# A change to a kernel

A Trainium2 kernel in raw Bass. Each change is traced through the code before it is run; then its result is given, and at the end why.

## The inputs

The reference program's inputs, by name, type and shape:

~~~text
x: float32 [32, 128, 128]
ctx_768: float32 [32, 128, 96]
mask_BxS_bk0: bool [32, 128]
L0_xattn_Wq: float32 [128, 128]
L0_xattn_Wkv: float32 [256, 96]
L0_ffn_router_w: float32 [128, 8]
L0_ffn_router_b: float32 [8]
L0_ffn_w1: float32 [8, 128, 256]
L0_ffn_b1: float32 [8, 256]
L0_ffn_w2: float32 [8, 256, 128]
L0_ffn_b2: float32 [8, 128]
L1_xattn_w_q: float32 [128, 1024]
L1_xattn_w_k: float32 [96, 1024]
L1_xattn_w_v: float32 [96, 1024]
L1_xattn_w_out: float32 [1024, 128]
L1_xattn_b_out: float32 [128]
L1_ffn_w_router: float32 [16, 128]
L1_ffn_gate_up_proj: float32 [16, 128, 512]
L1_ffn_down_proj: float32 [16, 256, 128]
L1_ffn_w_gate: float32 [256, 128]
L1_ffn_w_up: float32 [256, 128]
L1_ffn_w_down: float32 [128, 256]
~~~

## The kernel

This version passes the check below. Parts that the changes do not touch are left out, as marked.

~~~python
import numpy as np
import concourse.bass as bass
from concourse import mybir
from contextlib import ExitStack
F32 = mybir.dt.float32
BF16 = mybir.dt.bfloat16
I32 = mybir.dt.int32
U8 = mybir.dt.uint8
ALU = mybir.AluOpType
ACT = mybir.ActivationFunctionType
AX = mybir.AxisListType
NB = 32
P = 128
DM = 128
DC = 96
NH = 16
QH = 4
# ... lines 18 to 23 left out
E1, F1 = 16, 256
EPS = 1e-5
LAST = NB - 1
NQD = NB // QH
# ... lines 28 to 87 left out
def need(eng, sem, value):
    if isinstance(value, int) and value <= 0:
        return
    eng.wait_ge(sem, value)
def inside(b):
    return 0 <= b < NB
STEPS1 = range(-2, NB + 3)
def step_fills(b):
    if b < 0:
        order = [("q0", 0), ("q1", 0)] if b == -1 else []
    elif b == 0:
        order = [("q0", 1), ("q1", 1), ("q0", 2)]
    else:
        order = [("q1", b + 1), ("q0", b + 2), ("oT0", b - 1), ("oT1", b - 1), ("y", b - 1)]
    return [(name, n) for name, n in order if inside(n)]
def bank_for(name, n, b):
    if b >= LAST:
# ... lines 105 to 111 stand in the diff
    ns = (b + 2,) if b < 0 else (2, 3) if b == 0 else (b + 3,)
    return [n for n in ns if inside(n)]
FILL1, BANK_USES = {}, [0, 0, 0]
# ... lines 115 to 122 left out
MOVED1 = {b: b - STEPS1[0] for b in STEPS1}
# ... lines 124 to 130 left out
NT0, PER = E0 * CAP // (2 * P), CAP // (2 * P)
# ... lines 132 to 142 left out
NT1, TILES1 = NB + E1, NB + E1 - 1
# ... lines 144 to 147 left out
SCORE, ID = 2 * DM, 2 * DM + 1
XRING, YRING, XSEMS = 20, 8, 6
DEEP = 4
XPARTS = 4
XB = NB // XPARTS
EPARTS = 4
# ... lines 154 to 157 left out
def over_tiles0(body, drain=2):
    for t in range(NT0 + drain):
        body(t)
def within(t, n):
    return not isinstance(t, int) or 0 <= t < n
def build(nc, a, out):
    ctx = ExitStack()
    with ctx:
        def sb(name, shape, dt=F32):
            return ctx.enter_context(nc.sbuf_tensor(name, shape, dt))
        def sem(name):
            return ctx.enter_context(nc.semaphore(name))
        rows = sb("rows", [P, NB, W1])
# ... lines 171 to 204 left out
        with ExitStack() as front_only:
            def fsb(name, shape, dt=F32):
                return front_only.enter_context(nc.sbuf_tensor(name, shape, dt))
# ... lines 208 to 220 left out
            rdenf = fsb("rdenf", [P, QH, QH])
# ... lines 222 to 226 left out
        pl = [sb(f"pl{h}", [P, 2, QH, P], BF16) for h in range(2)]
        o1s = sb("o1s", [P, 2 * NH, D1])
# ... lines 229 to 235 stand in the diff
        wgu = sb("wgu", [DM, 2 * F1])
        wdn = sb("wdn", [P, 2, DM])
        tri = sb("tri", [P, P], BF16)
        ones = sb("ones", [P, P], BF16)
        rw = [sb("rw0", [DM, E0]), sb("rw1", [DM, E1])]
# ... lines 241 to 246 left out
        RT = [P, NB, E1]
        lg, wk, oh1, oh2, rk = [sb(n, RT) for n in ("lg", "wk", "oh1", "oh2", "rk")]
# ... lines 249 to 253 left out
        v1, v2, v3, v4 = [sb(n, [P, NB]) for n in ("v1", "v2", "v3", "v4")]
# ... lines 255 to 268 left out
        ntile, tcum, base1 = [sb(n, [P, E1]) for n in ("ntile", "tcum", "base1")]
# ... lines 270 to 279 left out
        sg1 = [kT[r // 2][:, 2 * (r % 2):2 * (r % 2) + 2, :] for r in range(DEEP)]
        xsT1 = [xsT[r // 2][:, r % 2, :] for r in range(DEEP)]
        hT1 = [hT[r // 2][:, :, (r % 2) * P:(r % 2 + 1) * P] for r in range(DEEP)]
# ... lines 283 to 288 left out
        xnFT = dn[:, :, :, :].rearrange("p e c d -> p (e c) d")
# ... lines 290 to 296 left out
        sf = ctx.enter_context(nc.psum_tensor("sf", [P, 4, 512], F32))
        mf = ctx.enter_context(nc.psum_tensor("mf", [P, 2, 512], F32))
        of = ctx.enter_context(nc.psum_tensor("of", [P, 512], F32))
        jf = ctx.enter_context(nc.psum_tensor("jf", [P, 512], F32))
        bank = [sf[:, n, :] for n in range(4)] + [mf[:, n, :] for n in range(2)] + [of[:, :]]
        cf0, cf = sf[:, 0, 0:P // 2].bitcast(BF16), mf[:, 0, 0:P // 2].bitcast(BF16)
# ... lines 303 to 308 stand in the diff
        masked, scored = sem("masked"), sem("scored")
        x_in = [sem(f"x_in{n}") for n in range(NQD)]
# ... lines 311 to 314 left out
        j_full, j_free, o_full, o_free = [sem(n) for n in ("j_full", "j_free", "o_full", "o_free")]
# ... lines 316 to 319 left out
        rdenf_done, xf_done = sem("rdenf_done"), sem("xf_done")
        vq_clear = sem("vq_clear")
        const_done = sem("const_done")
# ... lines 323 to 330 left out
        class Moe:
            def __init__(self, n):
# ... lines 333 to 339 left out
                self.y_evac = sem(f"y_evac_{n}")
# ... lines 341 to 349 left out
                self.sg_done = sem("sg_done")
                self.sh_done = sem("sh_done")
                self.sy_full = sem("sy_full")
                self.sy_done = sem("sy_done")
        M0, M1 = Moe(0), Moe(1)
        class Layer:
            def __init__(self):
                self.ctx_in = [sem(f"ctx_in{p}") for p in range(2)]
                self.pj_full = [sem(f"pj_full{n}") for n in range(3)]
                self.pj_free = [sem(f"pj_free{n}") for n in range(3)]
# ... lines 360 to 373 left out
            def free(self, eng, name, n):
                eng.wait_ge(self.pj_free[FILL1[name, n][0]], FILL1[name, n][1] + 1)
        L1 = Layer()
        NZERO = (-(-ZROW // (ZR * P)) + 1, -(-NT1 // ZR))
        with nc.Block() as block:
            NLATER, NEXPERTS, NWEIGHTS, NPADS = 16 * 10, 16 * 2 * EPARTS, 16 * 4, 16 * QH
# ... lines 380 to 483 left out
            def _(pool):
# ... lines 485 to 516 left out
                def rstd_second(n):
# ... lines 518 to 525 left out
                    nc.gpsimd.tensor_scalar(nb2[:, c], nb2[:, c], -1.0, None, ALU.mult).then_inc(root2, 1)
                def spread(b):
                    pool.wait_ge(j_free, J_USE["q", 0] + 1)
                    nc.gpsimd.tensor_tensor(qpadf[:, b, :, :], qTq[0][:, b * P:(b + 1) * P].unsqueeze(1).broadcast_to([P, QH, P]),
                                            hm4[:, :].unsqueeze(2).broadcast_to([P, QH, P]),
                                            ALU.mult).then_inc(qpadf_done, 1)
                    pool.wait_ge(qpadf_done, b + 1)
                    nc.gpsimd.tensor_copy(qpadfb[:, b, :, :], qpadf[:, b, :, :]).then_inc(qpadfb_done, 1)
                def scatter_front(r, b, k):
# ... lines 535 to 538 left out
                    nc.gpsimd.indirect_dma_start(
                        out=buf0[:, :], out_offset=bass.IndirectOffsetOnAxis(ap=slots0[:, k, b:b + 1], axis=0),
                        in_=xna0[:, b, :], in_offset=None, bounds_check=ZROW - 1, oob_is_err=False)\
                        .then_inc(M0.scattered, 16)
# ... lines 543 to 569 left out
                def fetch(t):
                    if t >= 4:
                        pool.wait_ge(e_used, 2 * (t - 3))
                    if t == 0 or t == QH:
                        for r in range(R0):
                            pool.wait_ge(M0.y_out[r], 16 * stores_of_tiles(r, NSOON if t == 0 else NT0))
                    for k in range(2):
                        rows_of, at = (eos, slots_soon[:, k, t:t + 1]) if t < QH else (eo0, slots0[:, k, t:t + 1])
                        nc.gpsimd.indirect_dma_start(
                            out=gb[t % 4 * 2 + k][:, :], out_offset=None, in_=rows_of[:, :],
                            in_offset=bass.IndirectOffsetOnAxis(ap=at, axis=0)).then_inc(e_in[t % 4][k], 16)
# ... lines 581 to 588 left out
                def attention():
# ... lines 590 to 597 left out
                    def bias(t):
                        pool.wait_ge(L1.xn_ready, t + 1)
                        nc.gpsimd.tensor_tensor(x[:, t, :], x[:, t, :], bo1[:, :], ALU.add).then_inc(L1.biased, 1)
                    def score(q):
                        c = slice(QH * q, QH * q + QH)
                        pool.wait_ge(sel_ready, NROUNDS + q + 1)
                        nc.gpsimd.tensor_tensor(v2[:, c], einv[:, :], v1[:, c], ALU.pow).then_inc(scored, 1)
# ... lines 605 to 610 left out
                    fetch(3)
                    bias(0)
                    bias(1)
                    root_before(2)
                    root_before(3)
# ... lines 616 to 623 stand in the diff
                        if inside(b + 3):
                            root_before(b + 3)
                        if inside(b - 2):
                            root_after(b - 2)
                        if b % QH == 0 and 0 <= b // QH - 2 < NQD - 1:
# ... lines 629 to 641 left out
                for b in range(NB):
                    if b == 0 or b == NSLOT:
                        pool.wait_ge(slots_ready, NROUNDS + 1 + b // NSLOT)
                    pool.wait_ge(M1.sy_done, b + 1)
# ... lines 646 to 649 left out
                for n in range(TILES1):
                    pool.wait_ge(M1.y_evac, n + 1)
# ... lines 652 to 655 left out
                for r in range(YRING):
                    pool.wait_ge(M1.y_out[r], 16 * len(range(r, TILES1, YRING)))
            @block.tensor
            def _(pe):
# ... lines 660 to 689 left out
                def scores(b):
# ... lines 691 to 697 left out
                    for c in range(QH):
                        rows = slice(32 * c, 32 * c + 32)
                        nc.tensor.matmul(sf[:, c, :], kTq[q % 2][rows, u * P:(u + 1) * P], qpadf[rows, s, :, :],
                                         start=True, stop=False)
                    if b == 0:
                        pe.wait_ge(selector_set, 2)
                    for j in range(QH):
                        for c in range(QH):
                            rows = slice(32 * c, 32 * c + QH)
# ... lines 707 to 710 left out
                def coarse(b, half):
# ... lines 712 to 721 left out
                    for j in range(QH):
                        for c in range(2):
                            rows = slice(64 * half + 32 * c, 64 * half + 32 * c + 32)
# ... lines 725 to 822 left out
                def fill(name, n):
# ... lines 824 to 843 left out
                    else:
                        pe.wait_ge(L1.moved_done, MOVED1[XMOVE[n]] + 1)
# ... lines 846 to 848 left out
                    last.then_inc(L1.pj_full[bk], 1)
                def keys(n):
# ... lines 851 to 856 stand in the diff
                    else:
                        pe.wait_ge(L1.v_free, 2 * n - 1)
                        pe.wait_ge(L1.moved_done, MOVED1[n - 2] + 1)
                    if n == 1:
                        L1.free(pe, "q0", 0)
                        L1.free(pe, "q1", 0)
                    for c in range(2):
                        for u in range(CB):
                            for i in range(QH):
                                rr = slice(32 * i, 32 * i + 32)
                                last = nc.tensor.matmul(banks[i][:, c * P:(c + 1) * P], wk1[rr, u, c * P:(c + 1) * P],
                                                        ctxT[n % 2][rr, u, :], start=(u == 0), stop=(u == CB - 1))
                    last.then_inc(L1.k_full, 1)
                def values_of(n):
                    pe.wait_ge(L1.ctx_in[n % 2], 16 * (n // 2 + 1))
# ... lines 872 to 878 stand in the diff
                        pe.wait_ge(L1.exp_done, 2 * n)
                        L1.free(pe, "oT0", n - 2)
                        if inside(n + 1):
                            L1.free(pe, "q0", n + 1)
# ... lines 883 to 888 left out
                def score_half(b, h):
                    p = b % 2
                    L1.free(pe, f"q{h}", b)
                    pe.wait_ge(L1.k_free, 2 * b + (1 + h if b >= 2 else 2))
                    if h == 0 and b >= 1:
                        pe.wait_ge(L1.v_free, 2 * b + 2)
                    need(pe, L1.exp_done, 2 * b + h)
                    for n in range(4):
                        for r in range(2):
                            rr = slice(D1 * r, D1 * r + D1)
                            nc.tensor.matmul(S1[:, r, n * P:(n + 1) * P], kT[p][rr, 4 * h + n, :], qT[p][rr, 4 * h + n, :],
                                             start=(n == 0), stop=False)
                    pe.wait_ge(L1.c_done, b + 1)
                    for n in range(4):
                        for r in range(2):
                            rr = slice(D1 * r, D1 * r + D1)
                            last = nc.tensor.matmul(S1[:, r, n * P:(n + 1) * P], sel1[rr, 4 * h + n, :], cT1[p][rr, :],
                                                    start=False, stop=(n == 3))
                            if n == 3:
                                last.then_inc(L1.s_full, 1)
                def coarse_half(b, h):
# ... lines 910 to 912 left out
                    if h == 0:
                        need(pe, L1.c_done, b)
                        pe.wait_ge(L1.moved_done, MOVED1[b - 2] + 1)
# ... lines 916 to 940 left out
                def turn(b):
                    if inside(b + 1):
                        pe.wait_ge(L1.max_done, 2 * (b + 2))
                        nc.tensor.transpose(cf, cmx1[(b + 1) % 2][:, :], identb[:, :]).then_inc(L1.c_full, 1)
                    need(pe, L1.moved_done, MOVED1[b])
                    for k, n in enumerate(moved_at(b)):
                        pe.wait_ge(L1.xn_ready, n + 1)
                        last = nc.tensor.transpose(M1p[:, 1, k * P:(k + 1) * P], xn[n % 2][:, :], ident[:, :])
                    if inside(b - 2):
                        pe.wait_ge(L1.xnF_ready, b - 1)
                        last = nc.tensor.transpose(M1p[:, 1, P:2 * P], rows[:, b - 2, 0:DM], ident[:, :])
                    if inside(b - 3):
                        last = nc.tensor.matmul(M1p[:, 1, 2 * P:2 * P + E1], xnFT[:, b - 3, :], rw[1][:, :],
                                                start=True, stop=True)
                    if ranked_at(b) is not None:
                        pe.wait_ge(sel_ready, NROUNDS + ranked_at(b) + 1)
                        last = rank_rows(M1p[:, 1, 2 * P + E1:2 * P + 5 * E1])
                    last.then_inc(L1.moved_full, 1)
                def attention():
                    turn(-2)
                    keys(0)
# ... lines 962 to 982 stand in the diff
                        coarse_half(b + 1, 0)
                        weigh(b - 1, 2)
                        fill("q1", b + 1)
                        if inside(b + 2):
                            fill("q0", b + 2)
# ... lines 988 to 996 left out
                        fill("y", b - 1)
                        if inside(b + 2):
                            keys(b + 2)
                def shared_gate(b):
                    if b == 0:
# ... lines 1002 to 1019 stand in the diff
                    score_half(LAST, 0)
                    weigh(LAST - 1, 2)
                    weigh(LAST - 1, 3)
                    score_half(LAST, 1)
                    fill("oT0", LAST - 1)
# ... lines 1025 to 1039 left out
                    shared_gate(3)
                    turn(LAST + 1)
                    shared_down(2)
                    turn(LAST + 2)
                    turn(LAST + 3)
# ... lines 1045 to 1054 stand in the diff
                warm(TAIL_WARM[3])
                pe.wait_ge(M0.scattered, 16 * 2 * NB)
                warm(LOAD_WARM)
                def last_ranks():
                    pe.wait_ge(sel_ready, NROUNDS + NQD)
# ... lines 1060 to 1062 left out
                    nc.tensor.matmul(jf[:, 0:E1], ones[:, :], selsum1[:, :], start=False, stop=True).then_inc(rank_ready, 1)
                def body(t):
                    q = t % 2
                    if t < NT0:
                        pe.wait_ge(M0.xs_in[t % R0], 16 * (t // R0 + 1))
# ... lines 1068 to 1070 left out
                        last.then_inc(M0.xt_full, 1)
                    if within(t - 1, NT0):
                        e = expert_of_tile(t - 1)
                        if t == 1:
                            pe.wait_ge(M0.w_in, 64)
                        pe.wait_ge(M0.xt_evac, t)
# ... lines 1077 to 1081 left out
                        last.then_inc(M0.h_full, 1)
                    if within(t - 2, NT0):
                        e = expert_of_tile(t - 2)
                        pe.wait_ge(M0.h_done, t - 1)
                        need(pe, M0.y_evac, t - 3)
                        for h in range(2):
                            for f in range(2):
                                last = nc.tensor.matmul(st_bank[q][:, h * DM:(h + 1) * DM],
                                                        hT[q][:, f, h * P:(h + 1) * P], w2r[:, e, f, :],
# ... lines 1091 to 1099 stand in the diff
                warm(SCATTER_WARM)
                pe.wait_ge(M1.scattered, 16 * NB)
                warm(LOAD_WARM)
                expert = [[pe.alloc_register(f"expert{k}{u}") for u in range(4)] for k in range(3)]
# ... lines 1104 to 1110 stand in the diff
                        pe.wait_ge(M1.scaled, t + 1)
                        need(pe, M1.xt_evac, t - 1)
                        nc.tensor.transpose(pj_bank[t % 2][:, 0:P], xs1[t % XRING][:, 0:DM], ident[:, :]).then_inc(M1.xt_full, 1)
                    if within(t - 2, TILES1):
                        n = t - 2
                        pe.wait_ge(M1.staged, n + 1)
                        pe.wait_ge(M1.xt_evac, n + 1)
                        need(pe, M1.h_done, n - DEEP + 1)
                        for c in range(4):
# ... lines 1120 to 1127 stand in the diff
                        for f in range(2):
                            last = nc.tensor.matmul(y_bank[n % 2], hT1[n % DEEP][:, f, :],
                                                    dn[:, bass.ds(e, 1), f, :].squeeze(1),
# ... lines 1131 to 1133 left out
            def _(act):
                for dst, name, done in ((wk0, "wk0", kv_loaded), (mask8, "mask", mask_loaded), (ident, "ident", ident_loaded),
                                        (wv0, "wv0", kv_loaded), (wq0, "wq0", q_loaded), (hm4, "hm4", q_loaded)):
                    act.dma_start(dst[(slice(None),) * len(dst.shape)], a[name]).then_inc(done, 16)
# ... lines 1138 to 1175 left out
                def front():
                    for b in STEPS:
# ... lines 1178 to 1182 left out
                        if "lg" in due:
                            n = due["lg"]
                            act.wait_ge(o_full, O_USE["lg", n] + 1)
                            nc.scalar.copy(lg0[:, n * QH:(n + 1) * QH, :].rearrange("p u e -> p (u e)"),
                                           of[:, 0:QH * E0]).then_inc(o_free, 1)
                        if within_batches(b):
                            exponential_front(b, 1)
                        if within_batches(b - 1):
# ... lines 1191 to 1193 left out
                            nc.scalar.copy(oE[(b - 1) % 2][:, :], of[:, :]).then_inc(o_free, 1)
# ... lines 1195 to 1200 left out
                        if "rT" in due:
                            act.wait_ge(o_full, O_USE["rT", due["rT"]] + 1)
                            nc.scalar.copy(xrTq[:, :], of[:, :]).then_inc(o_free, 1)
# ... lines 1204 to 1241 left out
                def exponential(b, h):
                    act.wait_ge(L1.s_full, 4 * b + 2 * h + 2)
                    if b >= 1:
                        act.wait_ge(L1.pl_done, 4 * (b - 1) + 2 * h + 2)
                    nc.scalar.activation(pT[h][:, :, :, :].rearrange("p r c n -> p r (c n)"), S1, ACT.Exp, scale=D1 ** -0.5)\
                        .then_inc(L1.exp_done, 1)
                def turn(b):
                    if inside(b + 1):
                        act.wait_ge(L1.c_full, b + 2)
                        nc.scalar.copy(cT1[(b + 1) % 2][:, :], cf).then_inc(L1.c_done, 1)
                    act.wait_ge(L1.moved_full, MOVED1[b] + 1)
                    if ranked_at(b) is not None:
                        nc.scalar.copy(rkq1[:, :, :].rearrange("p b e -> p (b e)"), M1p[:, 1, 2 * P + E1:2 * P + 5 * E1])
                    if inside(b - 3):
                        nc.scalar.copy(lg[:, b - 3, :], M1p[:, 1, 2 * P:2 * P + E1]).then_inc(L1.lg_done, 1)
                    ns = moved_at(b)
                    if b == 0:
                        nc.scalar.copy(xrn[0][:, :], M1p[:, 1, 0:P])
                        nc.scalar.copy(xrn[1][:, :], M1p[:, 1, P:2 * P]).then_inc(L1.moved_done, 1)
                    else:
                        if ns:
                            last = nc.scalar.copy(xrn[ns[0] % 2][:, :], M1p[:, 1, 0:P])
                        if inside(b - 2):
                            last = nc.scalar.copy(xnFT[:, b - 2, :], M1p[:, 1, P:2 * P])
                        if ns or inside(b - 2):
                            last.then_inc(L1.moved_done, 1)
                def attention():
                    turn(-2)
                    take_keys(0)
                    take("q0", 0)
                    take("q1", 0)
                    take_keys(1)
# ... lines 1274 to 1284 stand in the diff
                        exponential(b, 0)
                        take("q1", b + 1)
                        if inside(b + 2):
                            take("q0", b + 2)
# ... lines 1289 to 1292 left out
                        turn(b)
                        if inside(b + 2):
                            take_keys(b + 2)
# ... lines 1296 to 1303 stand in the diff
                    nc.scalar.activation(table[:, :], mhalf[:, 0:1], ACT.Silu)
                    take("oT0", LAST - 1)
                    take("oT1", LAST - 1)
                    shared_gate(0)
                    turn(LAST)
# ... lines 1309 to 1320 left out
                nc.scalar.activation(v4[:, :], v3[:, :], ACT.Exp).then_inc(odds_done, 1)
                nc.scalar.activation(table[:, :], mhalf[:, 0:1], ACT.Gelu)
                def body(t):
                    q = t % 2
                    if t == 0:
                        act.wait_ge(M0.w_in, 64)
                    if t < NT0:
                        act.wait_ge(M0.xt_full, t + 1)
                        need(act, M0.h_full, t - 1)
                        nc.scalar.copy(xsT[q][:, :, :], pj_bank[q][:, 0:2 * P]).then_inc(M0.xt_evac, 1)
                    if within(t - 1, NT0):
                        e = expert_of_tile(t - 1)
                        act.wait_ge(M0.h_full, t)
# ... lines 1334 to 1337 left out
                        last.then_inc(M0.h_done, 1)
# ... lines 1339 to 1345 left out
                def stage_weights(t):
# ... lines 1347 to 1350 left out
                    nc.scalar.copy(stage[t % DEEP], gu[:, bass.ds(e, 1), :].squeeze(1)).then_inc(M1.staged, 1)
                stage_weights(0)
                stage_weights(1)
                for t in range(TILES1 + 2):
                    if t < TILES1:
                        act.wait_ge(M1.xt_full, t + 1)
                        need(act, M1.h_full, t - DEEP + 1)
                        nc.scalar.copy(xsT1[t % DEEP], pj_bank[t % 2][:, 0:P]).then_inc(M1.xt_evac, 1)
                    if within(t - 2, TILES1):
# ... lines 1360 to 1362 left out
                        nc.scalar.activation(sg1[n % DEEP], g_bank[n % DEEP][:, 0:2 * P].rearrange("p (c n) -> p c n", c=2),
                                             ACT.Silu).then_inc(M1.h_act, 1)
# ... lines 1365 to 1367 left out
            def _(dve):
# ... lines 1369 to 1387 left out
                def link(ins):
                    chain[0] += 1
                    ins.then_inc(rt, 1)
                    dve.wait_ge(rt, chain[0])
                def pick(src, best, oh, nb):
                    tt = nc.vector.tensor_tensor
# ... lines 1394 to 1416 left out
                def choose_slots(r):
                    bs = round_batches(r)
                    nb, c, tt = len(bs), slice(bs[0], bs[-1] + 1), nc.vector.tensor_tensor
# ... lines 1420 to 1435 left out
                def count_chosen(r):
                    nb, tt = len(round_batches(r)), nc.vector.tensor_tensor
# ... lines 1438 to 1505 left out
                def evacuate(b, g):
                    dve.wait_ge(L1.pv_full, 4 * b + g + 1)
                    ov = of[:, 0:QH * (D1 + 1)].rearrange("p (h d) -> p h d", d=D1 + 1)
                    nc.vector.reciprocal(rden[:, :], ov[:, :, D1]).then_inc(L1.rden_done, 1)
                    dve.wait_ge(L1.rden_done, 4 * b + g + 1)
                    nc.vector.tensor_tensor(o1[b % 2][:, QH * g:QH * (g + 1), :], ov[:, :, 0:D1],
                                            rden[:, :].unsqueeze(2).broadcast_to([P, QH, D1]), ALU.mult)\
                        .then_inc(L1.pv_free, 1)
# ... lines 1514 to 1518 left out
                def half_max(b, h):
                    dve.wait_ge(L1.m_full, 2 * b + h + 1)
                    need(dve, L1.c_full, b - 1)
                    nc.vector.reduce_max(cmx1[b % 2][:, :].rearrange("p (r k) -> p r k", r=2)[:, :, 4 * h:4 * h + 4],
                                         M1p[:, :, :].rearrange("p r (c k) -> p r c k", c=4), AX.X).then_inc(L1.max_done, 1)
                def low_values(n):
                    for k, u in enumerate((2, 0)):
                        hi, lo = [va1[n % 2][part][:, 4 * u:4 * u + 8, 0:D1].rearrange("p (b h) d -> p b h d", b=2)
                                  for part in range(2)]
                        dve.wait_ge(L1.vh_done, 2 * n + k + 1)
                        nc.vector.tensor_tensor(lo, sf[:, u:u + 2, 0:UC].rearrange("p b (h d) -> p b h d", d=D1), hi,
                                                ALU.subtract).then_inc(L1.v_free, 1)
# ... lines 1531 to 1537 left out
                def combine(t):
                    for k in range(2):
                        dve.wait_ge(e_in[t % 4][k], 16 * (t // 4 + 1))
                        need(dve, e_used, 2 * t + k)
                        nc.vector.scalar_tensor_tensor(x[:, t, :], gb[t % 4 * 2 + k][:, :], wt[k][:, t:t + 1],
                                                       x[:, t, :], ALU.mult, ALU.add).then_inc(e_used, 1)
                def stats_before(t):
                    dve.wait_ge(e_used, 2 * t + 2)
                    nc.vector.bn_stats(stA[t % 2][:, :], x[:, t, :]).then_inc(L1.stA_done, 1)
                def aggregate_before(t):
# ... lines 1548 to 1550 left out
                    nc.vector.tensor_scalar(veA[:, t:t + 1], mvA[:, t, 1:2], EPS, None, ALU.add).then_inc(L1.veA_done, 1)
                def normal_before(t):
                    dve.wait_ge(L1.rsA_done, t + 1)
                    if t >= 2:
                        dve.wait_ge(L1.moved_full, MOVED1[XMOVE[t - 2]] + 1)
                    nc.vector.tensor_scalar(xn[t % 2][:, :], x[:, t, :], mvA[:, t, 0:1], rsA[:, t:t + 1],
                                            ALU.subtract, ALU.mult).then_inc(L1.xn_ready, 1)
# ... lines 1558 to 1560 left out
                def aggregate_after(n):
# ... lines 1562 to 1564 left out
                    nc.vector.tensor_scalar(veF[:, n:n + 1], mvF[:, n, 1:2], EPS, None, ALU.add).then_inc(L1.veF_done, 1)
                def normal_after(n):
                    dve.wait_ge(L1.rsF_done, n + 1)
                    nc.vector.tensor_scalar(rows[:, n, 0:DM], x[:, n, :], mvF[:, n, 0:1], rstd[:, n:n + 1],
                                            ALU.subtract, ALU.mult).then_inc(L1.xnF_ready, 1)
                def choose_expert(q):
                    tt, c, w = nc.vector.tensor_tensor, slice(QH * q, QH * q + QH), wk[:, 0:QH, :]
                    rv = rev[:, :].unsqueeze(1).broadcast_to([P, QH, E1])
                    dve.wait_ge(L1.lg_done, QH * q + QH)
# ... lines 1574 to 1578 left out
                    nc.vector.tensor_scalar(selq1[:, :, :], oh1[:, c, :], 1.0, None, ALU.mult).then_inc(sel_ready, 1)
                def keep_ranks(q):
                    tt, c = nc.vector.tensor_tensor, slice(QH * q, QH * q + QH)
                    dve.wait_ge(L1.lg_done, QH * q + 6)
# ... lines 1583 to 1587 left out
                def add_output(n):
                    L1.full(dve, "y", n)
                    dve.wait_ge(L1.biased, n + 1)
                    nc.vector.tensor_tensor(x[:, n, :], x[:, n, :], J1[L1.bank_of("y", n)][:, 0:DM], ALU.add)\
                        .then_inc(L1.pj_free[L1.bank_of("y", n)], 1)
                def attention():
# ... lines 1594 to 1597 left out
                    other_keys(1)
                    normal_before(2)
                    high_half(0, 0)
# ... lines 1601 to 1615 stand in the diff
                        evacuate(b - 1, 2)
                        high_half(b, 0)
                        if inside(b + 4):
                            stats_before(b + 4)
# ... lines 1620 to 1635 left out
                        if inside(b + 5):
                            combine(b + 5)
                        if inside(b + 4):
                            normal_before(b + 4)
                        if b == 3:
# ... lines 1641 to 1653 stand in the diff
                    evacuate(LAST - 1, 3)
                    high_half(LAST, 1)
                    normal_after(LAST - 2)
                    evacuate(LAST, 0)
# ... lines 1658 to 1672 left out
                    aggregate_after(LAST)
                    product(3)
# ... lines 1675 to 1680 stand in the diff
                    expert_slots()
                    for b in range(6, NB):
# ... lines 1683 to 1687 left out
                def slots_of(bs):
                    tt, n = nc.vector.tensor_tensor, len(bs)
# ... lines 1690 to 1716 stand in the diff
                                                 tcum[0:1, :].unsqueeze(1).broadcast_to([1, NT1, E1]), ALU.is_ge))
                    link(nc.vector.reduce_sum(tef[:, :], tile_past, AX.X))
                    nc.vector.tensor_scalar(tei[:, :], tef[:, :], float(E1 - 1), None, ALU.min).then_inc(slots_ready, 1)
                tt, ts = nc.vector.tensor_tensor, nc.vector.tensor_scalar
                dve.wait_ge(slots_ready, NROUNDS)
                tt(v3[:, :], v2[:, :], v1[:, :], ALU.subtract).then_inc(odds_done, 1)
# ... lines 1723 to 1726 left out
                nc.vector.scalar_tensor_tensor(sel1[:, :, :], ident[:, 0:NCH].unsqueeze(2).broadcast_to([P, NCH, P]), -1.0,
                                               ident[:, D1:D1 + NCH].unsqueeze(2).broadcast_to([P, NCH, P]),
                                               ALU.mult, ALU.subtract).then_inc(selector_set, 1)
                dve.wait_ge(M0.w_in, 64)
                def body(t):
                    if within(t - 2, NT0):
                        n = t - 2
                        dve.wait_ge(M0.y_full, n + 1)
                        need(dve, M0.y_out[n % R0], 16 * stores_of_tiles(n % R0, n))
                        nc.vector.tensor_tensor(ysb[n % R0][:, :, :],
                                                st_bank[n % 2][:, 0:2 * DM].rearrange("p (h d) -> p h d", h=2),
                                                b2r[:, expert_of_tile(n), :].unsqueeze(1).broadcast_to([P, 2, DM]), ALU.add)\
                            .then_inc(M0.y_evac, 1)
# ... lines 1740 to 1748 left out
                def scale(t):
                    dve.wait_ge(M1.xs_in[t % XSEMS], 16 * (t // XSEMS + 1))
# ... lines 1751 to 1757 stand in the diff
                        n = t - 2
                        dve.wait_ge(M1.h_act, n + 1)
                        need(dve, M1.y_full, n - DEEP + 1)
# ... lines 1761 to 1768 stand in the diff
                        nc.vector.tensor_tensor(ysb1[n % YRING], y_bank[n % 2], xs1[n % XRING][:, DM:2 * DM], ALU.add)\
                            .then_inc(M1.y_evac, 1)
# ... lines 1771 to 1828 left out
~~~

## The check

Each version is built for the chip and then run in the instruction-level simulator with its race detector on. The run must end, and the outputs must be finite and agree with the reference within bounds. A version can fail by a data race, a semaphore race, a deadlock, NaN or inf, wrong values, a read of memory that it has not written, or a refusal by the build. The simulator fills memory that was never written with NaN and refuses most reads of bytes that still belong to an earlier tile. The race detector takes semaphore waits and drains, with what follows from them, as order. Queue order serves between TensorE's matmuls and transposes, except in the row-tile case below; on another engine it does not order a compute instruction's write after an earlier compute instruction's read, whatever the distance. It also counts as data races, when nothing orders them, two engines on one PSUM bank and 32-partition quadrant, reads included; two matmuls from different row tiles of one tiling mode into one bank and quadrant; and two Pool instructions in which different Q7 cores both read or both write the same 16 partitions, the cores being counted from each operand's start partition. A wait on an engine's compute instruction covers its earlier compute instructions. Most reads of SBUF or PSUM bytes last written under another tensor's name are refused, padding included.

## Change 1, to the kernel above

~~~diff
--- before.py
+++ after.py
@@ -105,7 +105,7 @@
         return {"oT0": 0, "oT1": 2, "y": 0}[name]
     if (name, n) == ("q0", 2):
         return 2
-    if name == "q1" and n < 2:
+    if name == "q1" and n < 1:
         return 1
     return {"q0": 0, "q1": 2, "oT0": 1, "oT1": 2, "y": 2}[name]
 def moved_at(b):
@@ -229,7 +229,7 @@
         o1 = [o1s[:, p * NH:(p + 1) * NH, :] for p in range(2)]
         oT = sb("oT", [P, NCH, P])
         hT = [sb(f"hT{p}", [P, 2, 2 * P]) for p in range(2)]
-        sg = [sb(f"sg{p}", [P, 2, P]) for p in range(2)]
+        spare = sb("spare", [P, 2, 2 * P])
         xsT = [sb(f"xsT{p}", [DM, 2, P]) for p in range(2)]
         gb = [sb(f"gb{r}", [P, DM]) for r in range(RING)]
         hid = [sb(f"hid{p}", [P, F1]) for p in range(2)]
@@ -303,6 +303,10 @@
         S1, M1p, J1 = sf[:, 0:2, :], mf, [sf[:, 2, :], sf[:, 3, :], jf[:, :]]
         s_bank, st_bank, pj_bank = bank[0:2], bank[2:4], bank[4:6]
         g_bank, y_bank = bank[0:4], (of[:, 0:DM], jf[:, 0:DM])
+        def shared_bank(b):
+            return bank[b % 2] if b < 4 else bank[(0, 1, 4, 5)[b % 4]]
+        def down_bank(b):
+            return bank[2 if b >= 4 and b % 2 == 0 else 3][:, 0:DM]
         kv_loaded, ident_loaded, mask_loaded, q_loaded = [sem(n) for n in ("kv_loaded", "ident_loaded", "mask_loaded", "q_loaded")]
         later_loaded, experts_loaded, weights_loaded = sem("later_loaded"), sem("experts_loaded"), sem("weights_loaded")
         ones_set, selector_set = sem("ones_set"), sem("selector_set")
@@ -616,8 +620,8 @@
                     fetch(4)
                     fetch(5)
                     low_halves(0, 0)
+                    fetch(6)
                     bias(2)
-                    fetch(6)
                     low_halves(0, 1)
                     bias(3)
                     for b in range(1, STEPS1[-1] + 1):
@@ -851,6 +855,10 @@
                     banks = [mf[:, 0, :], mf[:, 1, :], sf[:, 2, :], sf[:, 3, :]]
                     if n < 2:
                         banks = [sf[:, 2 * n, :], sf[:, 2 * n + 1, :], of, jf]
+                    if n == 0:
+                        pe.wait_ge(M0.y_evac, NT0)
+                        pe.wait_ge(selector_set, 3)
+                        pe.wait_ge(weights_loaded, NWEIGHTS)
                     pe.wait_ge(L1.ctx_in[n % 2], 16 * (n // 2 + 1))
                     if n < 2:
                         need(pe, L1.k_free, 2 * n)
@@ -872,7 +880,6 @@
                     if n == 0:
                         pe.wait_ge(L1.exp_done, 2)
                         L1.free(pe, "q0", 1)
-                        L1.free(pe, "q1", 1)
                     elif n == 1:
                         pe.wait_ge(L1.v_free, 2)
                     else:
@@ -962,21 +969,21 @@
                     fill("q0", 0)
                     fill("q1", 0)
                     coarse_half(0, 0)
+                    keys(1)
                     coarse_half(0, 1)
-                    keys(1)
                     turn(-1)
                     score_half(0, 0)
                     fill("q0", 1)
+                    score_half(0, 1)
                     fill("q1", 1)
-                    score_half(0, 1)
                     coarse_half(1, 0)
                     values_of(0)
                     coarse_half(1, 1)
                     values_of(1)
+                    turn(0)
                     weigh(0, 0)
-                    turn(0)
+                    fill("q0", 2)
                     weigh(0, 1)
-                    fill("q0", 2)
                     keys(2)
                     for b in range(1, LAST):
                         score_half(b, 0)
@@ -1002,18 +1009,23 @@
                         pe.wait_ge(M1.w_in, 32)
                         pe.wait_ge(L1.exp_done, 2 * NB)
                     pe.wait_ge(L1.moved_done, MOVED1[b + 2] + 1)
-                    need(pe, M1.sh_done, b - 1)
+                    if b == 6:
+                        pe.wait_ge(L1.lg_done, NB)
+                        pe.wait_ge(L1.moved_done, MOVED1[LAST + 2] + 1)
+                    need(pe, M1.sh_done, b - 1 if b < 6 else b - 3)
                     for c in range(4):
-                        last = nc.tensor.matmul(s_bank[b % 2][:, c * P:(c + 1) * P], wgu[:, c * P:(c + 1) * P], xnFT[:, b, :],
+                        last = nc.tensor.matmul(shared_bank(b)[:, c * P:(c + 1) * P], wgu[:, c * P:(c + 1) * P], xnFT[:, b, :],
                                                 start=True, stop=True)
                     last.then_inc(M1.g_full, 1)
                 def shared_down(b):
                     if b == 0:
                         pe.wait_ge(L1.pj_free[1], BANK_USES[1])
+                    if b == 4:
+                        pe.wait_ge(L1.pj_free[0], BANK_USES[0])
                     pe.wait_ge(M1.sh_done, b + 1)
-                    need(pe, M1.sy_done, b)
+                    need(pe, M1.sy_done, b if b < 4 else b - 1)
                     for c in range(2):
-                        last = nc.tensor.matmul(st_bank[1][:, 0:DM], hT[b % 2][:, c, 0:P], wdn[:, c, :], start=(c == 0),
+                        last = nc.tensor.matmul(down_bank(b), hT1[b % DEEP][:, c, :], wdn[:, c, :], start=(c == 0),
                                                 stop=(c == 1))
                     last.then_inc(M1.sy_full, 1)
                 def drain():
@@ -1045,10 +1057,11 @@
                     shared_gate(4)
                     shared_down(3)
                     last_ranks()
-                    for b in range(6, NB + 2):
-                        if inside(b - 1):
-                            shared_gate(b - 1)
-                        shared_down(b - 2)
+                    for b in range(5, NB + 2):
+                        if inside(b):
+                            shared_gate(b)
+                        if b >= 6:
+                            shared_down(b - 2)
                 front()
                 pe.wait_ge(const_done, 15)
                 pe.wait_ge(slots_ready, NROUNDS)
@@ -1091,9 +1104,6 @@
                                                         start=(f == 0), stop=(f == 1))
                         last.then_inc(M0.y_full, 1)
                 over_tiles0(body)
-                pe.wait_ge(M0.y_evac, NT0)
-                pe.wait_ge(selector_set, 3)
-                pe.wait_ge(weights_loaded, NWEIGHTS)
                 attention()
                 drain()
                 pe.wait_ge(slots_ready, NROUNDS + 3)
@@ -1104,7 +1114,7 @@
                 def expert_of(t):
                     return pe.snap(expert[t // 4 % 3][t % 4], min_val=0, max_val=E1 - 1)
                 pe.wait_ge(M1.sy_done, NB)
-                for t in range(TILES1 + 4):
+                for t in range(TILES1 + 5):
                     if t < TILES1:
                         if t % 4 == 0:
                             pe.load(expert[t // 4 % 3], tei[0:1, t:t + 4])
@@ -1120,8 +1130,8 @@
                             last = nc.tensor.matmul(g_bank[n % DEEP][:, c * P:(c + 1) * P], stage[n % DEEP][:, c * P:(c + 1) * P],
                                                     xsT1[n % DEEP], start=True, stop=True)
                         last.then_inc(M1.h_full, 1)
-                    if within(t - 4, TILES1):
-                        n = t - 4
+                    if within(t - 5, TILES1):
+                        n = t - 5
                         e = expert_of(n)
                         pe.wait_ge(M1.h_done, n + 1)
                         need(pe, M1.y_evac, n - 1)
@@ -1274,11 +1284,11 @@
                     turn(-1)
                     exponential(0, 0)
                     take("q0", 1)
+                    exponential(0, 1)
                     take("q1", 1)
-                    exponential(0, 1)
                     take_values(0)
+                    turn(0)
                     take_values(1)
-                    turn(0)
                     take("q0", 2)
                     take_keys(2)
                     for b in range(1, LAST):
@@ -1296,8 +1306,9 @@
                 front()
                 def shared_gate(b):
                     act.wait_ge(M1.g_full, b + 1)
-                    need(act, M1.sh_done, b - 1)
-                    nc.scalar.activation(sg[b % 2][:, :, :], s_bank[b % 2][:, 0:2 * P], ACT.Silu).then_inc(M1.sg_done, 1)
+                    need(act, M1.sh_done, b - DEEP + 1)
+                    nc.scalar.activation(sg1[b % DEEP], shared_bank(b)[:, 0:2 * P].rearrange("p (c n) -> p c n", c=2),
+                                         ACT.Silu).then_inc(M1.sg_done, 1)
                 def drain():
                     exponential(LAST, 0)
                     exponential(LAST, 1)
@@ -1601,15 +1612,15 @@
                     normal_before(3)
                     half_max(1, 0)
                     high_half(0, 1)
+                    combine(4)
+                    stats_before(4)
                     low_values(0)
                     half_max(1, 1)
-                    low_values(1)
-                    evacuate(0, 0)
-                    combine(4)
-                    stats_before(4)
-                    evacuate(0, 1)
                     aggregate_before(4)
                     combine(5)
+                    evacuate(0, 0)
+                    low_values(1)
+                    evacuate(0, 1)
                     normal_before(4)
                     for b in range(1, LAST):
                         half_max(b + 1, 0)
@@ -1641,13 +1652,13 @@
                             nc.vector.tensor_copy(rows[:, :, ID].bitcast(I32), ids[:, :])
                 def product(b):
                     dve.wait_ge(M1.sg_done, b + 1)
-                    need(dve, M1.sy_full, b - 1)
-                    nc.vector.tensor_tensor(hT[b % 2][:, :, 0:P], sg[b % 2][:, :, :],
-                                            s_bank[b % 2][:, 2 * P:4 * P].rearrange("p (c n) -> p c n", c=2),
+                    need(dve, M1.sy_full, b - DEEP + 1)
+                    nc.vector.tensor_tensor(hT1[b % DEEP], sg1[b % DEEP],
+                                            shared_bank(b)[:, 2 * P:4 * P].rearrange("p (c n) -> p c n", c=2),
                                             ALU.mult).then_inc(M1.sh_done, 1)
                 def add_shared(b):
                     dve.wait_ge(M1.sy_full, b + 1)
-                    nc.vector.tensor_tensor(x[:, b, :], x[:, b, :], st_bank[1][:, 0:DM], ALU.add).then_inc(M1.sy_done, 1)
+                    nc.vector.tensor_tensor(x[:, b, :], x[:, b, :], down_bank(b), ALU.add).then_inc(M1.sy_done, 1)
                 def drain():
                     evacuate(LAST - 1, 2)
                     high_half(LAST, 0)
@@ -1675,6 +1686,7 @@
                     normal_after(LAST)
                     add_shared(2)
                     keep_ranks(NQD - 2)
+                    scores_of(0, NQD - 1)
                     choose_expert(NQD - 1)
                     product(4)
                     add_shared(3)
@@ -1690,27 +1702,29 @@
                     c = slice(bs[0], bs[-1] + 1)
                     link(tt(wk[:, 0:n, :], oh1[:, c, :], base1[:, :].unsqueeze(1).broadcast_to([P, n, E1]), ALU.mult))
                     link(nc.vector.reduce_sum(v4[:, c], wk[:, 0:n, :], AX.X))
-                    link(tt(v4[:, c], v4[:, c], v3[:, c], ALU.add))
+                    link(nc.vector.scalar_tensor_tensor(v4[:, c], v4[:, c], float(P), v3[:, c], ALU.mult, ALU.add))
                     nc.vector.tensor_scalar(slot[2][:, c], v4[:, c], 0.0, None, ALU.add).then_inc(slots_ready, 1)
+                def scores_of(q0, q1):
+                    c = slice(QH * q0, QH * q1)
+                    dve.wait_ge(scored, q1)
+                    link(nc.vector.tensor_scalar(v2[:, c], v2[:, c], 1.0, None, ALU.add))
+                    link(nc.vector.reciprocal(rows[:, c, SCORE], v2[:, c]))
                 def expert_slots():
                     tt, ts = nc.vector.tensor_tensor, nc.vector.tensor_scalar
                     c = slice(NB - QH, NB)
                     dve.wait_ge(rank_ready, 1)
-                    link(tt(wk[:, 0:QH, :], of[:, 0:QH * E1].rearrange("p (b e) -> p b e", e=E1), oh1[:, c, :], ALU.mult))
-                    link(nc.vector.reduce_sum(v3[:, c], wk[:, 0:QH, :], AX.X))
                     full = oh2[:, :, :].rearrange("p b e -> p (b e)").rearrange("p (e b) -> p e b", e=E1)
                     link(tt(full, jf[:, 0:E1].unsqueeze(2).broadcast_to([P, E1, NB]),
                             k128[:, :].unsqueeze(1).broadcast_to([P, E1, NB]), ALU.is_gt))
                     link(nc.vector.reduce_sum(ntile[:, :], full, AX.X))
                     link(nc.vector.tensor_tensor_scan(tcum[:, :], unit[:, :], ntile[:, :], 0.0, ALU.mult, ALU.add))
                     link(tt(base1[:, :], tcum[:, :], ntile[:, :], ALU.subtract))
-                    link(ts(base1[:, :], base1[:, :], float(P), None, ALU.mult))
-                    dve.wait_ge(scored, NQD)
-                    link(ts(v2[:, :], v2[:, :], 1.0, None, ALU.add))
-                    link(nc.vector.reciprocal(rows[:, :, SCORE], v2[:, :]))
                     slots_of(range(NSLOT))
                     product(5)
                     add_shared(4)
+                    link(tt(wk[:, 0:QH, :], of[:, 0:QH * E1].rearrange("p (b e) -> p b e", e=E1), oh1[:, c, :], ALU.mult))
+                    link(nc.vector.reduce_sum(v3[:, c], wk[:, 0:QH, :], AX.X))
+                    scores_of(NQD - 1, NQD)
                     slots_of(range(NSLOT, NB))
                 def tile_experts():
                     link(nc.vector.tensor_tensor(tile_past, tiota[:, :].unsqueeze(2).broadcast_to([1, NT1, E1]),
@@ -1751,7 +1765,7 @@
                     nc.vector.tensor_scalar(xs1[t % XRING][:, 0:DM], xs1[t % XRING][:, 0:DM],
                                             xs1[t % XRING][:, SCORE:SCORE + 1], None, ALU.mult).then_inc(M1.scaled, 1)
                 scale(0)
-                for t in range(TILES1 + 4):
+                for t in range(TILES1 + 5):
                     if t + 1 < TILES1:
                         scale(t + 1)
                     if within(t - 2, TILES1):
@@ -1761,8 +1775,8 @@
                         nc.vector.tensor_tensor(hT1[n % DEEP], sg1[n % DEEP],
                                                 g_bank[n % DEEP][:, 2 * P:4 * P].rearrange("p (c n) -> p c n", c=2),
                                                 ALU.mult).then_inc(M1.h_done, 1)
-                    if within(t - 4, TILES1):
-                        n = t - 4
+                    if within(t - 5, TILES1):
+                        n = t - 5
                         dve.wait_ge(M1.y_full, n + 1)
                         if n >= YRING:
                             dve.wait_ge(M1.y_out[n % YRING], 16 * (n // YRING))
~~~

### Trace

1. Hunks in order.
 - `bank_for`: `("q1", 1)` moves from bank 1 (`sf[:, 3, :]`) to bank 2 (`jf`).
 - SBUF: `sg` becomes `spare`, the same bytes.
 - `shared_bank`, `down_bank`: new bank choices.
 - Pool: `fetch(6)` before `bias(2)`.
 - `keys(0)` takes over three waits that stood before `attention()`.
 - `values_of(0)` drops the wait on q1,1.
 - PE prologue reordered: `keys(1)`, `score_half(0, 1)`, `turn(0)`, `fill("q0", 2)`.
 - `shared_gate`, `shared_down` and their loop: four gate banks, two down banks.
 - Expert loop: the y stage lags 5, on PE and DVE.
 - ACT and DVE prologues reordered; gates use `sg1`, `hT1`.
 - DVE `scores_of` and `expert_slots` reordered, with the factor P moved into `slots_of`.

2. Moved waits. `turn(-2)` now runs before the waits on `y_evac`, `selector_set` and `weights_loaded`. It writes `M1p[:, 1, 0:P]`, which is `bank[5]`, last read by ACT's `xsT` copy. The front loop's `pe.wait_ge(M0.xt_evac, t)` at t = NT0 covers every such copy. It uses `ident` and `xn[0]`, with `xn_ready` waited. The y results sit in `sf` banks 2 and 3, and `keys(0)` waits before touching any `sf` bank. This closes.

3. Gate banks. b = 4, 5, 6, 7, 8 use banks 0, 1, 4, 5, 0. Gate 5 waits `sh_done >= 4`, so product 3 has left bank 1. Gate 6 takes `mf` bank 0 after `lg_done >= NB` and the last `moved_done`, so ACT's reads of `mf` are over. Gate 8 waits `sh_done >= 5`, so product 4 has left bank 0; the last, 31, waits 28, product 27 on bank 5. All close.

4. Down banks. Downs 0 to 3 use bank 3 with `sy_done >= b`. Down 4 uses bank 2 after `pj_free[0] >= BANK_USES[0]`. Down 5 uses bank 3 and waits `sy_done >= 4`, which covers add 3. Down 6 waits 5, covering add 4 on bank 2. The expert stage then waits `sy_done >= NB`. Rings: `hT1` slot b % 4 waits `sy_full >= b - 3`, and `sg1` waits `sh_done >= b - 3`; each is exactly the reader four back. `sg1` lies in `kT`, whose last score reads precede gate 0's `exp_done >= 2 * NB`.

5. Could gate 6 before down 4 lock? Gate 6 needs product 2 and ACT's turns, which PE has already fed; DVE's `product(5)` needs gate 5, and `add_shared(4)` then needs down 4, which waits `sy_done >= 3`. `add_shared(2)` precedes. No cycle.

6. Expert lag 5. At PE trip t, `expert_of(t - 5)` belongs to group `(t - 5) // 4`, at least `t // 4 - 2`, so three register groups suffice. DVE's product for n = t - 2 waits `y_full >= t - 5`, tile t - 6, issued by PE in trip t - 1. The range `TILES1 + 5` reaches n = TILES1 - 1. This closes.

7. `scores_of(0, 7)` waits `scored >= 7`. Pool's score 6 falls at b = 32 by `0 <= b // QH - 2`; `normal_after(LAST)` just before already needs Pool's `root_after(31)` at b = 33. No cycle. The factor P moves to `scalar_tensor_tensor(v4, float(P), v3, mult, add)`, the same value. The last four columns of `v3` come before the second `slots_of`. NSLOT is set in a line left out; the first scatter needs it to be at most 28.

8. DVE's `evacuate(0, 0)` now precedes `low_values(1)`. PE's `weigh(0, 0)` needs batch 0 values, and `low_values(0)` precedes. ACT runs `turn(0)` before `take_values(1)`, and PE's `turn(0)` needs `max_done >= 4`, from `half_max(1, 1)`, also ahead. The body of `weigh` is left out, but its batch 0 operands do not need `low_values(1)`. `combine(4)` needs `fetch(4)`, and `fetch(6)` waits `e_used >= 6`, from combine 2; nothing here waits back.

9. Now `jf`. `keys(1)` writes `banks = [sf[:, 2, :], sf[:, 3, :], of, jf]`. The next writer of `jf` used to be `fill("q0", 2)`, after the coarse halves, values and weighing. It is now `fill("q1", 1)`, straight after `score_half(0, 1)`. What orders it after the readers of keys(1) in `jf`?
 - Bank 2's first use is count 0, so a `pj_free[2]` wait would ask nothing.
 - The printed q wait is `pe.wait_ge(L1.moved_done, MOVED1[XMOVE[n]] + 1)`, ACT's `turn(-1)`. ACT runs `take_keys(1)` before it, so ACT's share is covered.
 - DVE takes the remaining share in `other_keys(1)`.

10. Does any wait reach `other_keys(1)`? PE's `turn(-1)` waits `max_done >= 2`, that is both `half_max(0, ·)`. The DVE list after `other_keys(1)` starts its maxima at `half_max(1, 0)`, so batch 0's maxima lie before `other_keys(1)`; `max_done >= 2` does not cover it. `score_half(0, 1)` waits `k_free >= 2`, which keys(0) already meets, plus `c_done >= 1` and `exp_done >= 1`, both ACT's and neither behind `other_keys(1)`. `turn(-1)` also waits `xn_ready >= 2`, while `normal_before(2)` comes after. No printed wait closes this.

11. Which banks does `other_keys` read? Its body and much of `fill` are left out. In the earlier version `fill("q0", 1)` wrote `sf[:, 2, :]`, whose only printed cover was the ACT chain. For n >= 2, `score_half` wants `k_free` `1 + h`, which suggests one bank pair per half. Both fit ACT taking the `sf` pair and DVE taking `of` and `jf`. A hidden `k_free >= 4` wait in `fill` would close the suspicion, but it cannot be seen.

12. Is dropping `L1.free(pe, "q1", 1)` sound? `low_values` reads only `sf`, and q1,1 no longer lies there; q1,0 was freed at `keys(1)`. `fill("q0", 2)` shares `jf` with q1,1, and ACT takes q1,1 first; its bank-use wait sits in left-out code. This suspicion is weaker than step 10.

13. Forecast: the one access without a visible order is PE's `fill("q1", 1)` write to `jf` against DVE's read of keys(1) there. The Trainium skill's PSUM page says that two engines on one bank and quadrant collide with no arbitration, reads included, and must be guarded by semaphore. The detector counts this as a race whether or not the timing is lucky. The other hunks close, apart from the left-out lines named. A data race is the likelier result, with the hidden part of `fill` as the main doubt.

Verdict before the run: it fails with a data race (chance of passing: 42 in 100).

### Result

The version passed the check. It also gave the right result on a Trainium2 chip.

## Why change 1 passed

A near version failed with a data race:

~~~text
RaceCondition: Single-core race (core 0)
WRITE(tri) without proper synchronization with prior op WRITE(rdenf) which is DVE instruction #50, but this WRITE is only synchronized with DVE instructions through #48.
Prior Instruction I-17354 : DVE Reciprocal wait:S[j_full]>=8 out=[dt.float32@rdenf_set:[[16, 128], [1, 16]]] in=[dt.float32@jf_set+8:[[512, 128], [32, 16]]]  update:S[rdenf_done]++1
Current Instruction I-660 :  PL TensorCopy wait:S[later_loaded]>=160 out=[dt.bfloat16@tri_set:[[128, 128], [1, 128]]] in=[dt.float32@wk_set:[[512, 128], [1, 128]]]  update:S[const_done]++1
~~~

From that version to this one (the hunks that bear on the fault; 11 others are left out):

~~~diff
--- before.py
+++ after.py
@@ -230,4 +230,5 @@
         oT = sb("oT", [P, NCH, P])
         hT = [sb(f"hT{p}", [P, 2, 2 * P]) for p in range(2)]
+        spare = sb("spare", [P, 2, 2 * P])
         xsT = [sb(f"xsT{p}", [DM, 2, P]) for p in range(2)]
         gb = [sb(f"gb{r}", [P, DM]) for r in range(RING)]
~~~

The easiest place to break was the SBUF layout. `rdenf = fsb("rdenf", [P, QH, QH])` belongs to `front_only`. Tensors allocated after that block, `tri` among them, can take the bytes it released while front instructions are still running.

The change removes two `sg` tensors of 2 × 128 × 4 = 1024 bytes per partition each. It puts `spare = sb("spare", [P, 2, 2 * P])` in their position, 2 × 256 × 4 = 2048 bytes, so `wgu`, `wdn`, `tri` and everything allocated later keep their addresses. No printed line reads or writes `spare`; its size is its use.

The near version has neither `sg` nor `spare`. Its message names the pair: Pool's I-660 copy into `tri` and DVE's I-17354 reciprocal into `rdenf`, DVE instruction #50, while the copy is ordered only through #48. So `tri` came down onto `rdenf`'s bytes. `rdenf` and `tri` are allocated in both passing versions too, where 2048 bytes, of `sg` or of `spare`, stand before `tri`.

The deciding rule comes from the message and the code: two engines' writes to shared bytes need a semaphore path, and a reused address brings none. Eleven other hunks differ and are not printed; the heading of the diff gives them as not bearing on the fault.

The trace in hindsight. Step 13 went wrong; what steps 9 to 11 say of the printed waits holds. It made the suspected clash of `fill("q1", 1)` with `other_keys(1)` on `jf` the forecast, though step 11 itself conceded that the bodies of `other_keys` and `fill` were left out. An order that cannot be seen was counted as likely absent; step 13's "A data race is the likelier result" does not follow. The run reported no race there.

The real risk got one line: step 1's "`sg` becomes `spare`, the same bytes", and no later step took it up. The printed code shows why it matters: `fsb` tensors sit in `front_only`, and `tri` is allocated after `sg`. The equality 2 × 1024 = 2048 would have closed it.

The recounts in steps 3, 4, 6 and 7 hold: `sh_done >= 28` for gate 31, and `y_full >= t - 5` meaning tile t - 6. The second, weaker suspicion in step 12 was not reported as a fault either.

To carry over. When a change removes or resizes an SBUF tensor allocated after a released scope, compare the bytes and position of what replaces it. A shift can put a later tensor on a front tensor's bytes with no wait between their writers.
